# A change to a kernel

A Trainium2 kernel in raw Bass. Each change is traced through the code before it is run; then its result is given, and at the end why.

## The inputs

From the reference program:

~~~python
kernel_name = 'mk_adj_ffn_d1_adj_r2_b0a72b'
~~~

The reference program's inputs, by name, type and shape:

~~~text
x: float32 [64, 128, 256]
adj: float32 [64, 128, 128]
L0_gnn_Wv: float32 [256, 256]
L0_gnn_bv: float32 [256]
L0_gnn_aw: float32 [512, 1]
L0_gnn_ab: float32 [1]
L0_gnn_Wk: float32 [3, 256, 256]
L0_gnn_bk: float32 [3, 256]
L0_ffn_W_fc1: float32 [512, 256]
L0_ffn_b_fc1: float32 [512]
L0_ffn_W_in: float32 [2048, 512]
L0_ffn_conv_w: float32 [1024, 4]
L0_ffn_conv_b: float32 [1024]
L0_ffn_W_xproj: float32 [64, 1024]
L0_ffn_W_dt: float32 [1024, 32]
L0_ffn_b_dt: float32 [1024]
L0_ffn_A_log: float32 [1024, 16]
L0_ffn_D: float32 [1024]
L0_ffn_W_out: float32 [512, 1024]
L0_ffn_W_fc2: float32 [256, 512]
L0_ffn_b_fc2: float32 [256]
~~~

## The kernel

This version passes the check below. Parts that the changes do not touch are left out, as marked.

~~~python
from contextlib import ExitStack
import concourse.bass as bass
from concourse import mybir
F32 = mybir.dt.float32
ALU = mybir.AluOpType
ACT = mybir.ActivationFunctionType
BATCH, L, DIM = 64, 128, 256
P = 128
INNER = 1024
STATE = 16
RANK = 32
TAPS = 4
HID = 512
HOPS = 3
PAIR = 2
GROUPS = BATCH // PAIR
T = PAIR * L
KC = DIM // P
HC = HID // P
J = INNER // P
PROJ = RANK + 2 * STATE
SU = 4
Q = STATE // SU
U = J * Q
SLOTS = 4
EPS_LN = 1e-5
EPS_ROW = 1e-12
EARLY = (27, 29)
LATE = (2, 5, 9, 13, 17, 21)
Z_STEPS = (2, 3, 5, 7, 11, 13, 14, 15)
ACT_LEAD, POOL_LAG, PE_LAG = 2, 0, 1
def build(nc, x, adjT, w_inT, w_fc1, w_out, w_fc2T, w_vT, aw, bv, ab, wk, bk, b_fc1, conv_w, conv_b,
          w_xT, w_dtT, b_dt, a_log, skip, b_fc2, ident_in, out):
    bc_dram = nc.dram_tensor("bc_dram", [2, 2, STATE * T], F32).ap()
    x1_dram = nc.dram_tensor("x1_dram", [GROUPS, P, PAIR * DIM], F32).ap()
    with ExitStack() as ctx:
        def sb(name, shape):
            return ctx.enter_context(nc.sbuf_tensor(name, shape, F32))
        def sem(name):
            return ctx.enter_context(nc.semaphore(name))
        wxz = sb("wxz", [P, KC, 2 * INNER])
        wo = sb("wo", [P, J, DIM])
# ... lines 43 to 70 left out
        dbc = sb("dbc", [PROJ, T])
        xg = sb("xg", [P, PAIR, DIM])
        adjt = sb("adjt", [P, PAIR, L])
        xn = sb("xn", [P, PAIR, DIM])
# ... lines 75 to 86 left out
        def bank(name, shape):
            return ctx.enter_context(nc.psum_tensor(name, shape, F32))
        y_ps = bank("y_ps", [P, 2, 512])
# ... lines 90 to 98 left out
        def staged(*dims):
            n = 1
            for d in dims:
                n *= d
            v = stage[:, at[0]:at[0] + n]
            at[0] += n
            return v
        s_winT = staged(HC, 2 * INNER).rearrange("p (c e) -> p c e", c=HC)
        s_fc1 = staged(HC, DIM).rearrange("p (c e) -> p c e", c=HC)
# ... lines 108 to 116 left out
        s_alog = staged(J * STATE).rearrange("p (j s) -> p j s", j=J)
        names = """stands w_graph w_dense memsets reps_made attn_mm attn_made fold_mm folded bconv_made decay_exp decay_neg
        x_loaded adj_loaded stats aggr veps_made rstd_made normed transposed xT_made xnT_made
        e_mm e_biased e_leaky e_exp alpha_made u1_mm rowsum_eps rinv_made x1k_made u1T_mm u1T_made u2T_mm u2T_made
        h0_mm h_mm h0_made h_summed x1_made x1_stored x1_reloaded
        u_mm z_mm u_biased taps silu_u silu_z proj_mm dbc_made bc_stored b_loaded c_loaded
        dt_mm abs_relu soft_exp soft_ln delta_made du_made
        decays injected scanned c_times summed y_skip y_gated out_mm finished out_stored"""
        S = {n: sem(n) for n in names.split()}
        def wait(eng, name, value):
            if isinstance(value, int) and value <= 0:
                return
            eng.wait_ge(S[name], value)
        def stand(eng):
            eng.sem_inc(S["stands"], 1)
        def walk(eng, body, tail):
            body(eng, -2, 0, False, False, True)
            body(eng, -1, 1, False, True, True)
            body(eng, 0, 0, True, True, True)
            with eng.Fori(0, (GROUPS - 4) // 2) as i:
                body(eng, i * 2 + 1, 1, True, True, True)
                body(eng, i * 2 + 2, 0, True, True, True)
            body(eng, GROUPS - 3, 1, True, True, True)
            body(eng, GROUPS - 2, 0, True, True, False)
            body(eng, GROUPS - 1, 1, True, False, False)
            tail(eng, GROUPS, 0)
        def has_previous(k):
            return not (isinstance(k, int) and k <= 0)
        block = ctx.enter_context(nc.Block())
        GRAPH_LOADS = [
            (s_wvT, w_vT), (s_aw, aw), (s_bv, bv), (s_ab[64:65, :], ab), (ident[:, :], ident_in),
            (wks[:, :, :, :], wk), (rows[32:32 + HOPS, 0:DIM], bk), (rows[32:32 + HOPS, DIM:2 * DIM], bk),
        ]
        DENSE_LOADS = [
            (s_fc1, w_fc1), (s_winT, w_inT), (s_bfc1, b_fc1), (s_alog, a_log),
            (chan[:, 0:TAPS, :], conv_w), (chan[:, TAPS, :], conv_b), (chan[:, TAPS + 1, :], b_dt),
            (chan[:, TAPS + 2, :], skip), (wx[:, :, :], w_xT), (wdt, w_dtT), (s_wout, w_out), (s_fc2T, w_fc2T),
            (rows[64:65, 0:DIM], b_fc2), (rows[64:65, DIM:2 * DIM], b_fc2),
        ]
        FOLDS = KC * (2 * INNER // 512)
        @block.sync
        def _(sp):
            for dst, src in GRAPH_LOADS:
                sp.dma_start(dst, src).then_inc(S["w_graph"], 16)
            def body(sp, k, p, scan, dense, graph):
                g = k + 2
                if graph:
                    wait(sp, "x1_stored", 16 * g)
                    stand(sp)
                    wait(sp, "normed", 2 * g)
                    stand(sp)
                    sp.dma_start(xg[:, :, :], x[bass.ds(g * PAIR, PAIR)].rearrange("b t d -> t b d")
                                 if not isinstance(g, int) else
                                 x[g * PAIR:(g + 1) * PAIR].rearrange("b t d -> t b d")).then_inc(S["x_loaded"], 16)
                    wait(sp, "alpha_made", g)
                    stand(sp)
                    sp.dma_start(adjt[:, :, :], adjT[bass.ds(g * PAIR, PAIR)].rearrange("b j i -> j b i")
                                 if not isinstance(g, int) else
                                 adjT[g * PAIR:(g + 1) * PAIR].rearrange("b j i -> j b i")).then_inc(S["adj_loaded"], 16)
                if has_previous(k) and scan:
                    store_out(sp, k - 1)
                if scan:
                    wait(sp, "out_stored", 16 * k)
                    stand(sp)
                    sp.dma_start(last_x[:, :, :].rearrange("p b d -> p (b d)"),
                                 x1_dram[bass.ds(k, 1)].rearrange("a p n -> (a p) n")
                                 if not isinstance(k, int) else x1_dram[k]).then_inc(S["x1_reloaded"], 16)
                if dense:
                    g = k + 1
                    r = 1 - p
                    wait(sp, "dbc_made", g + 1)
                    stand(sp)
                    wait(sp, "b_loaded", 16 * g)
                    stand(sp)
                    sp.dma_start(bc_dram[r].rearrange("a (s t) -> (a s) t", s=STATE),
                                 dbc[RANK:PROJ, :]).then_inc(S["bc_stored"], 16)
                    wait(sp, "bc_stored", 16 * g + 16)
                    stand(sp)
                    wait(sp, "injected", U * (g - 1))
                    stand(sp)
                    sp.dma_start(bc[:, r, 0, :, :].rearrange("p s t -> p (s t)"),
                                 bc_dram[r, 0:1].to_broadcast([P, STATE * T])).then_inc(S["b_loaded"], 16)
                    wait(sp, "c_times", U * (g - 1))
                    stand(sp)
                    sp.dma_start(bc[:, r, 1, :, :].rearrange("p s t -> p (s t)"),
                                 bc_dram[r, 1:2].to_broadcast([P, STATE * T])).then_inc(S["c_loaded"], 16)
                if graph:
                    g = k + 2
                    wait(sp, "x1_made", g + 1)
                    stand(sp)
                    sp.dma_start(x1_dram[bass.ds(g, 1)].rearrange("a p n -> (a p) n")
                                 if not isinstance(g, int) else x1_dram[g],
                                 xg[:, :, :].rearrange("p b d -> p (b d)")).then_inc(S["x1_stored"], 16)
            def store_out(sp, g):
                wait(sp, "finished", g + 1)
                stand(sp)
                sp.dma_start(out[bass.ds(g * PAIR, PAIR)].rearrange("b t d -> t b d")
                             if not isinstance(g, int) else
                             out[g * PAIR:(g + 1) * PAIR].rearrange("b t d -> t b d"),
                             last_x[:, :, :]).then_inc(S["out_stored"], 16)
            def tail(sp, k, p):
                store_out(sp, k - 1)
                sp.wait_ge(S["out_stored"], 16 * GROUPS)
                sp.wait_ge(S["x1_stored"], 16 * GROUPS)
                sp.wait_ge(S["bc_stored"], 16 * GROUPS)
            walk(sp, body, tail)
        @block.gpsimd
        def _(pool):
            def body(pool, k, p, scan, dense, graph):
                r = 1 - p
                gd, gn = k + 1, k + 2
                for v in range(U):
                    if graph and v in (2, 26):
                        n = 2 * gn + (v == 26)
                        wait(pool, "aggr", n + 1)
                        stand(pool)
                        nc.gpsimd.tensor_scalar(veps[:, :], mv[:, :, 1], EPS_LN, None, ALU.add)\
                            .then_inc(S["veps_made"], 1)
                        wait(pool, "veps_made", n + 1)
                        nc.gpsimd.tensor_tensor(rstd[:, :], veps[:, :], halfs[:, :], ALU.pow)\
                            .then_inc(S["rstd_made"], 1)
                    if scan:
                        gate(pool, k, p, v)
                        if v >= POOL_LAG:
                            c_product(pool, k, p, v - POOL_LAG)
                        elif has_previous(k):
                            c_product(pool, k - 1, r, v + U - POOL_LAG)
                    if dense and v in EARLY:
                        step_size(pool, gd, r, EARLY.index(v))
                    if v in LATE and scan:
                        step_size(pool, k, p, len(EARLY) + LATE.index(v))
            def step_size(pool, g, r, j):
                if j == 0:
                    wait(pool, "soft_ln", g + 1)
                nc.gpsimd.tensor_tensor(delta[:, r, j, :], delta[:, r, j, :], du[:, r, j, :], ALU.add)\
                    .then_inc(S["delta_made"], 1)
                wait(pool, "delta_made", J * g + j + 1)
                nc.gpsimd.tensor_tensor(du[:, r, j, :], delta[:, r, j, :], u[:, r, j, :], ALU.mult)\
                    .then_inc(S["du_made"], 1)
            def gate(pool, k, p, v):
                if v % Q != 3:
                    return
                j = v // Q - 1
                if j < 0:
                    if not has_previous(k):
                        return
                    k, p, j = k - 1, 1 - p, J - 1
                wait(pool, "y_skip", J * k + j + 1)
                nc.gpsimd.tensor_tensor(zs[:, p, j, :], zs[:, p, j, :], yv[:, j % 2, :], ALU.mult)\
                    .then_inc(S["y_gated"], 1)
            def c_product(pool, k, p, v):
                if v == 0:
                    wait(pool, "c_loaded", 16 * k + 16)
                wait(pool, "scanned", U * k + v + 1)
                sl, q = v % SLOTS, v % Q
                nc.gpsimd.tensor_tensor(st[:, sl, :, :], st[:, sl, :, :], bc[:, p, 1, SU * q:SU * q + SU, :],
                                        ALU.mult).then_inc(S["c_times"], 1)
            def tail(pool, k, p):
                for v in range(POOL_LAG):
                    c_product(pool, k - 1, 1 - p, v + U - POOL_LAG)
                gate(pool, k, p, 3)
            walk(pool, body, tail)
        @block.scalar
        def _(act):
            for dst, src in DENSE_LOADS:
                act.dma_start(dst, src).then_inc(S["w_dense"], 16)
            act.wait_ge(S["attn_mm"], 1)
            nc.scalar.activation(wj_rep[:, :, :], g0[:, 0:KC * P].rearrange("p (c e) -> p c e", c=KC), ACT.Copy)
            nc.scalar.activation(wi_rep[:, :, :], g0[:, KC * P:2 * KC * P].rearrange("p (c e) -> p c e", c=KC),
                                 ACT.Copy)
            nc.scalar.activation(c0[:, :], g1[:, 0:1], ACT.Copy).then_inc(S["attn_made"], 1)
            def fold_out(act, v, first):
                if v == 1 and first:
                    act.wait_ge(S["w_dense"], 16 * len(DENSE_LOADS))
                    nc.scalar.activation(decay[:, :, :], s_alog, ACT.Exp).then_inc(S["decay_exp"], 1)
                    act.wait_ge(S["fold_mm"], 1)
                    nc.scalar.activation(bxz[:, :], y_ps[:, 0, 0:2 * J], ACT.Copy).then_inc(S["folded"], 1)
                n = v - 2 if first else FOLDS + v
                if not (0 <= n < FOLDS if first else n < FOLDS + J):
                    return
                act.wait_ge(S["fold_mm"], n + 2)
                if n < FOLDS:
                    c, e = n // (FOLDS // KC), n % (FOLDS // KC)
                    a = nc.scalar.activation(wxz[:, c, 512 * e:512 * e + 512], y_ps[:, n % 2, :], ACT.Copy)
                else:
                    a = nc.scalar.activation(wo[:, n - FOLDS, :], y_ps[:, n % 2, 0:DIM], ACT.Copy)
                a.then_inc(S["folded"], 1)
            def decays(act, k, p, v):
                j, q, sl = v // Q, v % Q, v % SLOTS
                if v == 0 and isinstance(k, int) and k == 0:
                    act.wait_ge(S["decay_neg"], 1)
                if q == 0:
                    wait(act, "delta_made", J * k + j + 1)
                wait(act, "scanned", U * k + v + 1 - SLOTS)
                for s in range(SU):
                    a = nc.scalar.activation(
                        dec[:, sl, s, :].rearrange("p (b t) -> p b t", b=PAIR)[:, :, 1:],
                        delta[:, p, j, :].rearrange("p (b t) -> p b t", b=PAIR)[:, :, 1:],
                        ACT.Exp, scale=decay[:, j, SU * q + s:SU * q + s + 1])
                a.then_inc(S["decays"], 1)
            def body(act, k, p, scan, dense, graph):
                r = 1 - p
                if scan:
                    for v in range(ACT_LEAD):
                        decays(act, k, p, v)
                for v in range(U):
                    if scan and v + ACT_LEAD < U:
                        decays(act, k, p, v + ACT_LEAD)
                    if dense:
                        dense_act(act, k + 1, r, v)
                    if not scan:
                        fold_out(act, v, not dense)
                    if graph:
                        graph_act(act, k + 2, p, v)
            def silu_half(act, g, r, h):
                b = slice(4 * h, 4 * h + 4)
                wait(act, "taps", (TAPS - 1) * (J * g + 4 * h + 4))
                nc.scalar.activation(u[:, r, b, :], u[:, r, b, :], ACT.Silu).then_inc(S["silu_u"], 1)
                wait(act, "z_mm", J * g + 4 * h + 4)
                wait(act, "out_mm", J * (g - 1))
                for j in range(4 * h, 4 * h + 4):
                    a = nc.scalar.activation(zs[:, r, j, :], z_ps[:, j % 4, :], ACT.Silu,
                                             bias=bxz[:, J + j:J + j + 1])
                a.then_inc(S["silu_z"], 1)
            def dense_act(act, g, r, v):
                if v % 2 == 1 and v < 2 * J:
                    j = v // 2
                    wait(act, "u_mm", J // 2 * g + j // 2 + 1)
                    wait(act, "taps", (TAPS - 1) * (J * g + j - 1))
                    nc.scalar.activation(upad[:, j % 2, :, TAPS - 1:],
                                         u_ps[:, j % 2, :].rearrange("p (b t) -> p b t", b=PAIR),
                                         ACT.Identity, bias=bxz[:, j:j + 1])
                    wait(act, "y_skip", J * (g - 2) + j + 1)
                    if isinstance(g, int) and g == 0 and j == 0:
                        act.wait_ge(S["bconv_made"], 2)
                    nc.scalar.activation(u[:, r, j, :], u_ps[:, j % 2, :], ACT.Identity, bias=bconv[:, j:j + 1],
                                         scale=chan[:, TAPS - 1, j:j + 1]).then_inc(S["u_biased"], 1)
                if v == 10:
                    silu_half(act, g, r, 0)
                if v == 18:
                    silu_half(act, g, r, 1)
                if v == 20:
                    wait(act, "proj_mm", g + 1)
                    wait(act, "bc_stored", 16 * g)
                    nc.scalar.activation(dbc[:, :], x_ps, ACT.Copy).then_inc(S["dbc_made"], 1)
                if 22 <= v < 22 + J // 2:
                    for j in range(2 * (v - 22), 2 * (v - 22) + 2):
                        wait(act, "dt_mm", J // 2 * g + j // 2 + 1)
                        if j == 0:
                            wait(act, "injected", U * (g - 1))
                        bias = chan[:, TAPS + 1, j:j + 1]
                        nc.scalar.activation(delta[:, r, j, :], d_ps[:, j % 4, :], ACT.Abs, bias=bias)
                        nc.scalar.activation(du[:, r, j, :], d_ps[:, j % 4, :], ACT.Relu, bias=bias)\
                            .then_inc(S["abs_relu"], 1)
                if v == 26:
                    wait(act, "abs_relu", J * g + J)
                    nc.scalar.activation(delta[:, r, :, :], delta[:, r, :, :], ACT.Exp, scale=-1.0)\
                        .then_inc(S["soft_exp"], 1)
                    wait(act, "soft_exp", g + 1)
                    nc.scalar.activation(delta[:, r, :, :], delta[:, r, :, :], ACT.Ln, bias=1.0)\
                        .then_inc(S["soft_ln"], 1)
            def graph_act(act, g, p, v):
                if v == 5:
                    wait(act, "transposed", 2 * g + 1)
                    nc.scalar.activation(xT[:, :, :].rearrange("p c t -> p (c t)"), g0[:, :], ACT.Copy)\
                        .then_inc(S["xT_made"], 1)
                if v == 7:
                    wait(act, "e_mm", g + 1)
                    nc.scalar.activation(att[:, :, :].rearrange("p b i -> p (b i)"), g0[:, 0:PAIR * L],
                                         ACT.Identity, bias=c0[:, 0:1]).then_inc(S["e_biased"], 1)
                if v == 9:
                    wait(act, "e_leaky", g + 1)
                    nc.scalar.activation(att[:, :, :], att[:, :, :], ACT.Exp).then_inc(S["e_exp"], 1)
                if v == 13:
                    wait(act, "rinv_made", g + 1)
                    for b in range(PAIR):
                        a = nc.scalar.activation(x1k[:, b, :], g0[:, b * DIM:(b + 1) * DIM], ACT.Copy,
                                                 scale=rinv[:, b:b + 1])
                    a.then_inc(S["x1k_made"], 1)
                if v == 14:
                    wait(act, "u1T_mm", g + 1)
                    nc.scalar.activation(u1T[:, :, :].rearrange("p c t -> p (c t)"), g1[:, :], ACT.Copy)\
                        .then_inc(S["u1T_made"], 1)
                if v == 16:
                    wait(act, "u2T_mm", g + 1)
                    nc.scalar.activation(u2T.rearrange("p c t -> p (c t)"), g0[:, :], ACT.Copy)\
                        .then_inc(S["u2T_made"], 1)
                if v == 21:
                    wait(act, "h0_mm", g + 1)
                    nc.scalar.activation(x1k[:, :, :].rearrange("p b d -> p (b d)"), g1[:, :], ACT.Copy)\
                        .then_inc(S["h0_made"], 1)
                if v == 29:
                    wait(act, "transposed", 2 * g + 2)
                    wait(act, "z_mm", J * (g - 1))
                    nc.scalar.activation(xnT[:, p, :, :].rearrange("p c t -> p (c t)"), g1[:, :], ACT.Copy)\
                        .then_inc(S["xnT_made"], 1)
            walk(act, body, lambda act, k, p: None)
        @block.tensor
        def _(pe):
            pe.wait_ge(S["w_graph"], 16 * len(GRAPH_LOADS))
            pe.wait_ge(S["reps_made"], 2)
            pe.wait_ge(S["memsets"], 2)
            for half in range(2):
                for c in range(KC):
                    for m in range(KC):
                        nc.tensor.matmul(g0[:, (half * KC + c) * P:(half * KC + c + 1) * P],
                                         s_wvT[:, m, c * P:(c + 1) * P], s_awrep[:, half * KC + m, :],
                                         start=(m == 0), stop=(m == KC - 1))
            for h in range(2 * KC):
                nc.tensor.matmul(g1[:, 0:1], s_bvrep[:, h % KC, :], s_aw[:, h:h + 1],
                                 start=(h == 0), stop=False)
            nc.tensor.matmul(g1[:, 0:1], one1, s_ab[64:65, :], start=False, stop=True).then_inc(S["attn_mm"], 1)
            pe.wait_ge(S["attn_made"], 1)
            def fold(pe, v, first):
                if v == 1 and first:
                    pe.wait_ge(S["w_dense"], 16 * len(DENSE_LOADS))
                    for j in range(2 * J):
                        for m in range(HC):
                            mm = nc.tensor.matmul(y_ps[:, 0, j:j + 1], s_winT[:, m, j * P:(j + 1) * P],
                                                  s_bfc1[:, m:m + 1], start=(m == 0), stop=(m == HC - 1))
                    mm.then_inc(S["fold_mm"], 1)
                n = v - 2 if first else FOLDS + v
                if not (0 <= n < FOLDS if first else n < FOLDS + J):
                    return
                pe.wait_ge(S["folded"], max(1, n))
                for m in range(HC):
                    if n < FOLDS:
                        c, e = n // (FOLDS // KC), n % (FOLDS // KC)
                        mm = nc.tensor.matmul(y_ps[:, n % 2, :], s_fc1[:, m, c * P:(c + 1) * P],
                                              s_winT[:, m, 512 * e:512 * e + 512],
                                              start=(m == 0), stop=(m == HC - 1))
                    else:
                        j = n - FOLDS
                        mm = nc.tensor.matmul(y_ps[:, n % 2, 0:DIM], s_wout[:, m, j * P:(j + 1) * P],
                                              s_fc2T[:, m, :], start=(m == 0), stop=(m == HC - 1))
                mm.then_inc(S["fold_mm"], 1)
            def body(pe, k, p, scan, dense, graph):
                r = 1 - p
                for v in range(U):
                    if dense:
                        dense_pe(pe, k + 1, r, v)
                    if not scan:
                        fold(pe, v, not dense)
                    if graph:
                        graph_pe(pe, k + 2, p, v)
                    if scan:
                        project_out(pe, k, p, v)
                        if v >= PE_LAG:
                            state_sum(pe, k, p, v - PE_LAG)
                        elif has_previous(k):
                            state_sum(pe, k - 1, r, v + U - PE_LAG)
            def state_sum(pe, k, p, v):
                j, q, sl = v // Q, v % Q, v % SLOTS
                wait(pe, "c_times", U * k + v + 1)
                if q == 0:
                    wait(pe, "y_skip", J * k + j - 1)
                    if isinstance(k, int) and k == 0 and j == 0:
                        pe.wait_ge(S["folded"], 1 + FOLDS + J)
                for s in range(SU):
                    mm = nc.tensor.matmul(y_ps[:, j % 2, 0:T], ident[:, :], st[:, sl, s, :],
                                          start=(q == 0 and s == 0), stop=(q == Q - 1 and s == SU - 1))
                mm.then_inc(S["summed"], 1)
            def project_out(pe, k, p, v):
                if v % Q != 1:
                    return
                j = v // Q - 2
                if j < 0:
                    if not has_previous(k):
                        return
                    k, p, j = k - 1, 1 - p, j + J
                if j == 0:
                    wait(pe, "finished", k)
                    nc.tensor.matmul(o_ps[:, :, :].rearrange("p b d -> p (b d)"), one1, bo_row,
                                     start=True, stop=False, skip_group_check=True)
                wait(pe, "y_gated", J * k + j + 1)
                for b in range(PAIR):
                    mm = nc.tensor.matmul(o_ps[:, b, :], zs[:, p, j, b * L:(b + 1) * L], wo[:, j, :],
                                          start=False, stop=(j == J - 1), skip_group_check=True)
                mm.then_inc(S["out_mm"], 1)
            def dense_pe(pe, g, r, v):
                if v % 4 == 0 and v < 2 * J:
                    wait(pe, "xnT_made", g + 1)
                    wait(pe, "u_biased", J * g + v // 2)
                    if v == 0:
                        wait(pe, "dbc_made", g)
                        if isinstance(g, int) and g == 0:
                            pe.wait_ge(S["folded"], 1 + FOLDS)
                    for j in (v // 2, v // 2 + 1):
                        for c in range(KC):
                            mm = nc.tensor.matmul(u_ps[:, j % 2, :], wxz[:, c, j * P:(j + 1) * P],
                                                  xnT[:, r, c, :], start=(c == 0), stop=(c == KC - 1))
                    mm.then_inc(S["u_mm"], 1)
                if v in Z_STEPS:
                    j = Z_STEPS.index(v)
                    if j == 0:
                        wait(pe, "abs_relu", J * g)
                    wait(pe, "silu_z", 2 * g + j // 4)
                    for c in range(KC):
                        mm = nc.tensor.matmul(z_ps[:, j % 4, :], wxz[:, c, INNER + j * P:INNER + (j + 1) * P],
                                              xnT[:, r, c, :], start=(c == 0), stop=(c == KC - 1))
                    mm.then_inc(S["z_mm"], 1)
                if v in (17, 19):
                    h = int(v == 19)
                    wait(pe, "silu_u", 2 * g + h + 1)
                    if h == 0:
                        wait(pe, "u_biased", J * g + J)
                    for j in range(4 * h, 4 * h + 4):
                        mm = nc.tensor.matmul(x_ps, wx[:, j, :], u[:, r, j, :], start=(j == 0), stop=(j == J - 1))
                    if h == 1:
                        mm.then_inc(S["proj_mm"], 1)
                if 21 <= v < 21 + J // 2:
                    m = v - 21
                    wait(pe, "dbc_made", g + 1)
                    if m == 0:
                        wait(pe, "silu_z", 2 * g + 2)
                    if m >= 2:
                        wait(pe, "abs_relu", J * g + 2 * m - 2)
                    for j in (2 * m, 2 * m + 1):
                        mm = nc.tensor.matmul(d_ps[:, j % 4, :], wdt[:, j * P:(j + 1) * P], dbc[0:RANK, :],
                                              start=True, stop=True)
                    mm.then_inc(S["dt_mm"], 1)
            def graph_pe(pe, g, p, v):
                if v == 4 or v == 28:
                    second = v == 28
                    dst = g1 if second else g0
                    wait(pe, "normed", 2 * g + 1 + second)
                    if second:
                        wait(pe, "h0_made", g + 1)
                    else:
                        wait(pe, "h_summed", g)
                    for c in range(KC):
# ... lines 548 to 551 left out
                if v == 6:
                    wait(pe, "xT_made", g + 1)
                    for b in range(PAIR):
                        for c in range(KC):
                            cols = xT[:, c, b * L:(b + 1) * L]
                            nc.tensor.matmul(g0[:, b * L:(b + 1) * L], wi_rep[:, c, :], cols,
                                             start=(c == 0), stop=False)
                            mm = nc.tensor.matmul(g0[:, b * L:(b + 1) * L], cols, wj_rep[:, c, :],
                                                  start=False, stop=(c == KC - 1))
                    mm.then_inc(S["e_mm"], 1)
                if v == 11:
                    wait(pe, "alpha_made", g + 1)
                    wait(pe, "xnT_made", g)
                    for b in range(PAIR):
                        nc.tensor.matmul(g0[:, b * DIM:(b + 1) * DIM], att[:, b, :], xn[:, b, :],
                                         start=True, stop=True)
                    for b in range(PAIR):
                        mm = nc.tensor.matmul(g1[:, b:b + 1], att[:, b, :], one_col[:, 0:1], start=True, stop=True)
                    mm.then_inc(S["u1_mm"], 1)
                if v == 13:
                    wait(pe, "rinv_made", g + 1)
                    for c in range(KC):
                        for b in range(PAIR):
                            mm = nc.tensor.matmul(g1[:, c * T + b * L:c * T + (b + 1) * L],
                                                  xn[:, b, c * P:(c + 1) * P], att[:, b, :], start=True, stop=True)
                    mm.then_inc(S["u1T_mm"], 1)
                if v == 15:
                    wait(pe, "x1k_made", g + 1)
                    for c in range(KC):
                        for b in range(PAIR):
                            mm = nc.tensor.matmul(g0[:, c * T + b * L:c * T + (b + 1) * L],
                                                  x1k[:, b, c * P:(c + 1) * P], att[:, b, :], start=True, stop=True)
                    mm.then_inc(S["u2T_mm"], 1)
                if v in (16, 18):
# ... lines 586 to 604 left out
            def tail(pe, k, p):
                for v in range(Q + 2):
                    project_out(pe, k, p, v)
                    if v < PE_LAG:
                        state_sum(pe, k - 1, 1 - p, v + U - PE_LAG)
            walk(pe, body, tail)
        @block.vector
        def _(dve):
# ... lines 613 to 617 left out
            nc.vector.memset(upad[:, :, :, :], 0.0).then_inc(S["memsets"], 1)
            dve.wait_ge(S["w_graph"], 16 * len(GRAPH_LOADS))
            nc.vector.tensor_copy(s_awrep, s_aw[:, :, None].to_broadcast([P, 2 * KC, P])).then_inc(S["reps_made"], 1)
            nc.vector.tensor_copy(s_bvrep, s_bv[:, :, None].to_broadcast([P, KC, P])).then_inc(S["reps_made"], 1)
            def inject(dve, k, p, v):
                j, q, sl = v // Q, v % Q, v % SLOTS
                if v == 0:
                    wait(dve, "b_loaded", 16 * k + 16)
                if q == 0:
                    wait(dve, "du_made", J * k + j + 1)
                wait(dve, "summed", U * k + v + 1 - SLOTS)
                nc.vector.tensor_tensor(st[:, sl, :, :], du[:, p, j, None, :].to_broadcast([P, SU, T]),
                                        bc[:, p, 0, SU * q:SU * q + SU, :], ALU.mult).then_inc(S["injected"], 1)
            def scan_unit(dve, k, p, v):
                sl = v % SLOTS
                wait(dve, "decays", U * k + v + 1)
                wait(dve, "injected", U * k + v + 1)
                flat = st[:, sl, :, :].rearrange("p s t -> p (s t)")
                nc.vector.tensor_tensor_scan(flat, dec[:, sl, :, :].rearrange("p s t -> p (s t)"), flat, 0.0,
                                             ALU.mult, ALU.add).then_inc(S["scanned"], 1)
            def skip_term(dve, k, p, v):
                if v % Q != 2:
                    return
                j = v // Q - 1
                if j < 0:
                    if not has_previous(k):
                        return
                    k, p, j = k - 1, 1 - p, J - 1
                wait(dve, "summed", U * k + Q * (j + 1))
                wait(dve, "y_gated", J * k + j - 1)
                nc.vector.scalar_tensor_tensor(yv[:, j % 2, :], u[:, p, j, :], chan[:, TAPS + 2, j:j + 1],
                                               y_ps[:, j % 2, 0:T], ALU.mult, ALU.add).then_inc(S["y_skip"], 1)
            def finish(dve, k):
                wait(dve, "out_mm", J * k + J)
                wait(dve, "x1_reloaded", 16 * k + 16)
                nc.vector.tensor_tensor(last_x[:, :, :], o_ps[:, :, :], last_x[:, :, :], ALU.add)\
                    .then_inc(S["finished"], 1)
            def tap(dve, g, r, v, second):
                if not 2 <= v < 2 * J + 2:
                    return
                j = v // 2 - 1
                m = 2 * (v % 2) + second
                n = (TAPS - 1) * (J * g + j) + m
                if m == TAPS - 1:
                    return
                dst = u[:, r, j, :].rearrange("p (b t) -> p b t", b=PAIR)
                if m == 0:
                    wait(dve, "u_biased", J * g + j + 1)
                else:
                    wait(dve, "taps", n)
                nc.vector.scalar_tensor_tensor(dst, upad[:, j % 2, :, m:m + L], chan[:, m, j:j + 1], dst,
                                               ALU.mult, ALU.add).then_inc(S["taps"], 1)
            def graph_dve(dve, g, v, late):
                if (v, late) in ((1, 0), (25, 0)):
                    second = v == 25
                    if second:
                        wait(dve, "x1_made", g + 1)
                    else:
                        wait(dve, "x_loaded", 16 * g + 16)
                    for b in range(PAIR):
                        a = nc.vector.bn_stats(bstat[:, b, :], xg[:, b, :])
                    a.then_inc(S["stats"], 1)
                if (v, late) in ((1, 1), (25, 1)):
                    second = v == 25
                    wait(dve, "stats", 2 * g + 1 + second)
                    stand(dve)
                    for b in range(PAIR):
                        a = nc.vector.bn_aggr(mv[:, b, :], bstat[:, b, :])
                    a.then_inc(S["aggr"], 1)
                if (v, late) in ((3, 0), (27, 0)):
                    second = v == 27
                    wait(dve, "rstd_made", 2 * g + 1 + second)
                    if second:
                        wait(dve, "h_mm", g + 1)
                    else:
                        wait(dve, "transposed", 2 * g)
                    for b in range(PAIR):
                        a = nc.vector.tensor_scalar(xn[:, b, :], xg[:, b, :], mv[:, b, 0:1], rstd[:, b:b + 1],
                                                    ALU.subtract, ALU.mult)
                    a.then_inc(S["normed"], 1)
                if (v, late) == (8, 0):
                    wait(dve, "e_biased", g + 1)
                    nc.vector.scalar_tensor_tensor(att[:, :, :], att[:, :, :], 0.2, att[:, :, :],
                                                   ALU.mult, ALU.max).then_inc(S["e_leaky"], 1)
                if (v, late) == (10, 0):
                    wait(dve, "e_exp", g + 1)
                    wait(dve, "adj_loaded", 16 * g + 16)
                    nc.vector.tensor_tensor(att[:, :, :], att[:, :, :], adjt[:, :, :], ALU.mult)\
                        .then_inc(S["alpha_made"], 1)
                if (v, late) == (12, 0):
                    wait(dve, "u1_mm", g + 1)
                    nc.vector.tensor_scalar(rowsum[:, :], g1[:, 0:PAIR], EPS_ROW, None, ALU.add)\
                        .then_inc(S["rowsum_eps"], 1)
                    wait(dve, "rowsum_eps", g + 1)
                    nc.vector.reciprocal(rinv[:, :], rowsum[:, :]).then_inc(S["rinv_made"], 1)
                if (v, late) == (24, 0):
                    wait(dve, "h0_made", g + 1)
                    wait(dve, "h_mm", g + 1)
                    for b in range(PAIR):
                        a = nc.vector.scalar_tensor_tensor(x1k[:, b, :], g0[:, b * DIM:(b + 1) * DIM],
                                                           rinv[:, b:b + 1], x1k[:, b, :], ALU.mult, ALU.add)
                    a.then_inc(S["h_summed"], 1)
                if (v, late) == (24, 1):
                    wait(dve, "h_summed", g + 1)
                    nc.vector.scalar_tensor_tensor(xg[:, :, :], x1k[:, :, :], 0.0, xg[:, :, :],
                                                   ALU.max, ALU.add).then_inc(S["x1_made"], 1)
            def body(dve, k, p, scan, dense, graph):
                r = 1 - p
                if dense and not scan:
                    dve.wait_ge(S["decay_exp"], 1)
                    nc.vector.tensor_scalar(decay[:, :, :], decay[:, :, :], -1.0, None, ALU.mult)\
                        .then_inc(S["decay_neg"], 1)
                    dve.wait_ge(S["folded"], 1)
                    nc.vector.tensor_tensor(bconv[:, :], bxz[:, 0:J], chan[:, TAPS - 1, :], ALU.mult)\
                        .then_inc(S["bconv_made"], 1)
                    dve.wait_ge(S["bconv_made"], 1)
                    nc.vector.tensor_tensor(bconv[:, :], bconv[:, :], chan[:, TAPS, :], ALU.add)\
                        .then_inc(S["bconv_made"], 1)
                if scan:
                    inject(dve, k, p, 0)
                for v in range(U):
                    if dense:
                        tap(dve, k + 1, r, v, 0)
                    if scan and v + 1 < U:
                        inject(dve, k, p, v + 1)
                    if dense:
                        tap(dve, k + 1, r, v, 1)
                    if graph:
                        graph_dve(dve, k + 2, v, 0)
                    if scan:
                        scan_unit(dve, k, p, v)
                        skip_term(dve, k, p, v)
                        if v == 7 and has_previous(k):
                            finish(dve, k - 1)
                    if graph:
                        graph_dve(dve, k + 2, v, 1)
            def tail(dve, k, p):
                skip_term(dve, k, p, 2)
                finish(dve, k - 1)
            walk(dve, body, tail)
def kernel(**inputs):
    import numpy as np
    import concourse.bacc as bacc
    from concourse.bass_utils import run_bass_kernel_spmd
    a = {n: np.asarray(v) for n, v in inputs.items()}
    def chunks(w):
        return w.reshape(w.shape[0] // P, P, *w.shape[1:]).swapaxes(0, 1)
    g, f = "L0_gnn_", "L0_ffn_"
    ins = {
# ... lines 767 to 776 left out
    }
    nc = bacc.Bacc("TRN2", target_bir_lowering=False, num_devices=1, dynamic_dma_scratch_size=1024)
    arrays, args = {}, {}
    for name, v in ins.items():
        v = np.ascontiguousarray(v)
        arrays[name + "_dram"] = v
        args[name] = nc.dram_tensor(name + "_dram", v.shape, mybir.dt.from_np(v.dtype), kind="ExternalInput").ap()
    out = nc.dram_tensor("out_dram", (BATCH, L, DIM), F32, kind="ExternalOutput").ap()
    build(nc, **args, out=out)
    r = run_bass_kernel_spmd(nc, [arrays], core_ids=[0])
    return r.results[0]["out_dram"]
~~~

## The check

Each version is built for the chip and then run in the instruction-level simulator with its race detector on. The run must end, and the outputs must be finite and agree with the reference within bounds. A version can fail by a data race, a semaphore race, a deadlock, NaN or inf, wrong values, a read of memory that it has not written, or a refusal by the build. The simulator fills memory that was never written with NaN and refuses most reads of bytes that still belong to an earlier tile.

## Change 1, to the kernel above

~~~diff
--- before.py
+++ after.py
@@ -27,6 +27,7 @@
 EPS_ROW = 1e-12
 EARLY = (27, 29)
 LATE = (2, 5, 9, 13, 17, 21)
+TURN = 10
 Z_STEPS = (2, 3, 5, 7, 11, 13, 14, 15)
 ACT_LEAD, POOL_LAG, PE_LAG = 2, 0, 1
 def build(nc, x, adjT, w_inT, w_fc1, w_out, w_fc2T, w_vT, aw, bv, ab, wk, bk, b_fc1, conv_w, conv_b,
@@ -130,16 +131,21 @@
         def stand(eng):
             eng.sem_inc(S["stands"], 1)
         def walk(eng, body, tail):
-            body(eng, -2, 0, False, False, True)
-            body(eng, -1, 1, False, True, True)
-            body(eng, 0, 0, True, True, True)
+            body(eng, -3, 1, False, False, False, True)
+            body(eng, -2, 0, False, False, True, True)
+            body(eng, -1, 1, False, True, True, True)
+            body(eng, 0, 0, True, True, True, True)
             with eng.Fori(0, (GROUPS - 4) // 2) as i:
-                body(eng, i * 2 + 1, 1, True, True, True)
-                body(eng, i * 2 + 2, 0, True, True, True)
-            body(eng, GROUPS - 3, 1, True, True, True)
-            body(eng, GROUPS - 2, 0, True, True, False)
-            body(eng, GROUPS - 1, 1, True, False, False)
+                body(eng, i * 2 + 1, 1, True, True, True, True)
+                body(eng, i * 2 + 2, 0, True, True, True, True)
+            body(eng, GROUPS - 3, 1, True, True, True, False)
+            body(eng, GROUPS - 2, 0, True, True, False, False)
+            body(eng, GROUPS - 1, 1, True, False, False, False)
             tail(eng, GROUPS, 0)
+        def graph_step(k, p, v, ends, begins):
+            if v < TURN:
+                return (k + 2, p, v + U - TURN) if ends else None
+            return (k + 3, 1 - p, v - TURN) if begins else None
         def has_previous(k):
             return not (isinstance(k, int) and k <= 0)
         block = ctx.enter_context(nc.Block())
@@ -158,9 +164,16 @@
         def _(sp):
             for dst, src in GRAPH_LOADS:
                 sp.dma_start(dst, src).then_inc(S["w_graph"], 16)
-            def body(sp, k, p, scan, dense, graph):
-                g = k + 2
-                if graph:
+            def body(sp, k, p, scan, dense, ends, begins):
+                if ends:
+                    g = k + 2
+                    wait(sp, "x1_made", g + 1)
+                    stand(sp)
+                    sp.dma_start(x1_dram[bass.ds(g, 1)].rearrange("a p n -> (a p) n")
+                                 if not isinstance(g, int) else x1_dram[g],
+                                 xg[:, :, :].rearrange("p b d -> p (b d)")).then_inc(S["x1_stored"], 16)
+                g = k + 3
+                if begins:
                     wait(sp, "x1_stored", 16 * g)
                     stand(sp)
                     wait(sp, "normed", 2 * g)
@@ -200,13 +213,6 @@
                     stand(sp)
                     sp.dma_start(bc[:, r, 1, :, :].rearrange("p s t -> p (s t)"),
                                  bc_dram[r, 1:2].to_broadcast([P, STATE * T])).then_inc(S["c_loaded"], 16)
-                if graph:
-                    g = k + 2
-                    wait(sp, "x1_made", g + 1)
-                    stand(sp)
-                    sp.dma_start(x1_dram[bass.ds(g, 1)].rearrange("a p n -> (a p) n")
-                                 if not isinstance(g, int) else x1_dram[g],
-                                 xg[:, :, :].rearrange("p b d -> p (b d)")).then_inc(S["x1_stored"], 16)
             def store_out(sp, g):
                 wait(sp, "finished", g + 1)
                 stand(sp)
@@ -222,12 +228,13 @@
             walk(sp, body, tail)
         @block.gpsimd
         def _(pool):
-            def body(pool, k, p, scan, dense, graph):
+            def body(pool, k, p, scan, dense, ends, begins):
                 r = 1 - p
-                gd, gn = k + 1, k + 2
+                gd = k + 1
                 for v in range(U):
-                    if graph and v in (2, 26):
-                        n = 2 * gn + (v == 26)
+                    gs = graph_step(k, p, v, ends, begins)
+                    if gs and gs[2] in (2, 26):
+                        n = 2 * gs[0] + (gs[2] == 26)
                         wait(pool, "aggr", n + 1)
                         stand(pool)
                         nc.gpsimd.tensor_scalar(veps[:, :], mv[:, :, 1], EPS_LN, None, ALU.add)\
@@ -286,15 +293,16 @@
                                  ACT.Copy)
             nc.scalar.activation(c0[:, :], g1[:, 0:1], ACT.Copy).then_inc(S["attn_made"], 1)
             def fold_out(act, v, first):
-                if v == 1 and first:
+                if v == TURN and first:
                     act.wait_ge(S["w_dense"], 16 * len(DENSE_LOADS))
                     nc.scalar.activation(decay[:, :, :], s_alog, ACT.Exp).then_inc(S["decay_exp"], 1)
-                    act.wait_ge(S["fold_mm"], 1)
+                if v == U - 1 and first:
+                    act.wait_ge(S["fold_mm"], FOLDS + 1)
                     nc.scalar.activation(bxz[:, :], y_ps[:, 0, 0:2 * J], ACT.Copy).then_inc(S["folded"], 1)
-                n = v - 2 if first else FOLDS + v
+                n = v - TURN if first else FOLDS + v
                 if not (0 <= n < FOLDS if first else n < FOLDS + J):
                     return
-                act.wait_ge(S["fold_mm"], n + 2)
+                act.wait_ge(S["fold_mm"], n + 1 if first else n + 2)
                 if n < FOLDS:
                     c, e = n // (FOLDS // KC), n % (FOLDS // KC)
                     a = nc.scalar.activation(wxz[:, c, 512 * e:512 * e + 512], y_ps[:, n % 2, :], ACT.Copy)
@@ -314,7 +322,7 @@
                         delta[:, p, j, :].rearrange("p (b t) -> p b t", b=PAIR)[:, :, 1:],
                         ACT.Exp, scale=decay[:, j, SU * q + s:SU * q + s + 1])
                 a.then_inc(S["decays"], 1)
-            def body(act, k, p, scan, dense, graph):
+            def body(act, k, p, scan, dense, ends, begins):
                 r = 1 - p
                 if scan:
                     for v in range(ACT_LEAD):
@@ -324,10 +332,11 @@
                         decays(act, k, p, v + ACT_LEAD)
                     if dense:
                         dense_act(act, k + 1, r, v)
-                    if not scan:
-                        fold_out(act, v, not dense)
-                    if graph:
-                        graph_act(act, k + 2, p, v)
+                    if not scan and not dense:
+                        fold_out(act, v, not ends)
+                    gs = graph_step(k, p, v, ends, begins)
+                    if gs:
+                        graph_act(act, *gs)
             def silu_half(act, g, r, h):
                 b = slice(4 * h, 4 * h + 4)
                 wait(act, "taps", (TAPS - 1) * (J * g + 4 * h + 4))
@@ -428,17 +437,19 @@
             nc.tensor.matmul(g1[:, 0:1], one1, s_ab[64:65, :], start=False, stop=True).then_inc(S["attn_mm"], 1)
             pe.wait_ge(S["attn_made"], 1)
             def fold(pe, v, first):
-                if v == 1 and first:
-                    pe.wait_ge(S["w_dense"], 16 * len(DENSE_LOADS))
+                if v == U - 1 and first:
+                    pe.wait_ge(S["folded"], FOLDS)
                     for j in range(2 * J):
                         for m in range(HC):
                             mm = nc.tensor.matmul(y_ps[:, 0, j:j + 1], s_winT[:, m, j * P:(j + 1) * P],
                                                   s_bfc1[:, m:m + 1], start=(m == 0), stop=(m == HC - 1))
                     mm.then_inc(S["fold_mm"], 1)
-                n = v - 2 if first else FOLDS + v
+                n = v - TURN if first else FOLDS + v
                 if not (0 <= n < FOLDS if first else n < FOLDS + J):
                     return
-                pe.wait_ge(S["folded"], max(1, n))
+                if n == 0:
+                    pe.wait_ge(S["w_dense"], 16 * len(DENSE_LOADS))
+                wait(pe, "folded", n - 1 if first else n)
                 for m in range(HC):
                     if n < FOLDS:
                         c, e = n // (FOLDS // KC), n % (FOLDS // KC)
@@ -450,15 +461,16 @@
                         mm = nc.tensor.matmul(y_ps[:, n % 2, 0:DIM], s_wout[:, m, j * P:(j + 1) * P],
                                               s_fc2T[:, m, :], start=(m == 0), stop=(m == HC - 1))
                 mm.then_inc(S["fold_mm"], 1)
-            def body(pe, k, p, scan, dense, graph):
+            def body(pe, k, p, scan, dense, ends, begins):
                 r = 1 - p
                 for v in range(U):
                     if dense:
                         dense_pe(pe, k + 1, r, v)
-                    if not scan:
-                        fold(pe, v, not dense)
-                    if graph:
-                        graph_pe(pe, k + 2, p, v)
+                    if not scan and not dense:
+                        fold(pe, v, not ends)
+                    gs = graph_step(k, p, v, ends, begins)
+                    if gs:
+                        graph_pe(pe, *gs)
                     if scan:
                         project_out(pe, k, p, v)
                         if v >= PE_LAG:
@@ -721,13 +733,13 @@
                     wait(dve, "h_summed", g + 1)
                     nc.vector.scalar_tensor_tensor(xg[:, :, :], x1k[:, :, :], 0.0, xg[:, :, :],
                                                    ALU.max, ALU.add).then_inc(S["x1_made"], 1)
-            def body(dve, k, p, scan, dense, graph):
+            def body(dve, k, p, scan, dense, ends, begins):
                 r = 1 - p
                 if dense and not scan:
                     dve.wait_ge(S["decay_exp"], 1)
                     nc.vector.tensor_scalar(decay[:, :, :], decay[:, :, :], -1.0, None, ALU.mult)\
                         .then_inc(S["decay_neg"], 1)
-                    dve.wait_ge(S["folded"], 1)
+                    dve.wait_ge(S["folded"], FOLDS + 1)
                     nc.vector.tensor_tensor(bconv[:, :], bxz[:, 0:J], chan[:, TAPS - 1, :], ALU.mult)\
                         .then_inc(S["bconv_made"], 1)
                     dve.wait_ge(S["bconv_made"], 1)
@@ -742,15 +754,16 @@
                         inject(dve, k, p, v + 1)
                     if dense:
                         tap(dve, k + 1, r, v, 1)
-                    if graph:
-                        graph_dve(dve, k + 2, v, 0)
+                    gs = graph_step(k, p, v, ends, begins)
+                    if gs:
+                        graph_dve(dve, gs[0], gs[2], 0)
                     if scan:
                         scan_unit(dve, k, p, v)
                         skip_term(dve, k, p, v)
                         if v == 7 and has_previous(k):
                             finish(dve, k - 1)
-                    if graph:
-                        graph_dve(dve, k + 2, v, 1)
+                    if gs:
+                        graph_dve(dve, gs[0], gs[2], 1)
             def tail(dve, k, p):
                 skip_term(dve, k, p, 2)
                 finish(dve, k - 1)
~~~

### Trace

1. The diff in its order.
   - `TURN = 10` is new.
   - `walk` gains a body at k=-3, and flag `graph` splits into `ends`/`begins`. `graph_step` is new.
   - SP: the x1 store (`x1_made`, `x1_stored`, `xg`, `x1_dram`) moves to the head of the body, and the loads of `xg`/`adjt` serve g=k+3.
   - Pool: `veps`/`rstd` follow `graph_step`.
   - ACT: `fold_out` has new steps, `bxz` is copied at v=31, and the `fold_mm` counts change.
   - ACT and PE bodies: `fold` runs only where neither scan nor dense is set.
   - PE `fold`: the bias sums move to v=31, and the `folded` waits change (`y_ps` banks 0 and 1).
   - DVE: `bconv` waits for `folded` at FOLDS+1, and graph steps are shifted.

2. Group coverage. `begins` is true for k=-3..28 (the loop ends at k=28), so g=0..31 begin. `ends` is true for k=-2..29, so g=0..31 end. Steps 0..21 of group g run at k=g-3, v=10..31, and steps 22..31 at k=g-2, v=0..9. Each step runs once per group, in order.

3. Parity: `xnT[:, p]` is written at graph step 29, which lies in the `ends` half with (k+2, p), so parity equals that of g. The other half passes 1-p for k+3. Dense reads `xnT[:, r]` for g=k+1 with r=1-p, which matches. The overwrite guard is `wait(act, "z_mm", J * (g - 1))`, which counts groups 0..g-2, the earlier owner of that half; it suffices after the shift too.

4. SP, middle trip k=10. It waits for `x1_made` 13 (DVE, v=2 late) and stores x1 of group 12. The load of x for g=13 waits for `x1_stored` 208, which covers groups 0..12, and for `normed` 26, whose last increment is group 12's step 27 at v=5. DVE needs this x at v=11. `alpha_made` 13 came at k=9, v=20. SP then reaches `store_out`, needing `finished` 10 from DVE v=7. No cycle. At k=-3 the waits are for 0 and `wait` skips them.

5. Reload of `x1_dram[31]` at k=31: the last `x1_stored` wait before it is 16*31 at k=28, and the store of group 31 goes out at k=29. The old text likewise had no wait for 512 before the tail. Shared-queue DMAs are not ordered by the queue alone, as the Trainium skill's DMA page (DMA: Bandwidth & Descriptors) says, so this pair stays a blemish, but the change moves the store earlier and removes no wait for it.

6. Can the shifted steps deadlock? Middle trip: DVE v=11 stats and aggr, Pool v=12 `rstd_made`, DVE v=13 normed, PE v=14 transposed, ACT v=15 xT, PE v=16 e_mm, ACT v=17 e_biased, DVE v=18 e_leaky, ACT v=19 exp, DVE v=20 alpha, PE v=21 u1, DVE v=22 rinv, ACT v=23 x1k, PE v=25 u2T, ACT v=26. Pool before v=12 needs `scanned` of unit 11, issued before DVE's late aggr. ACT at v=17 needs `scanned` for unit 15 in `decays(19)`; DVE at v=18 is past it. `silu_half` at v=18 needs taps finished at DVE v=17. ACT v=20 needs `proj_mm` from PE v=19, whose wait is `silu_u` from ACT v=18. No ring appears. Second half: aggr at v=3, Pool at v=4, DVE at v=5, PE at v=6, ACT at v=7; again forward only.

7. First fold pass, k=-3. FOLDS = 2*4 = 8, so n=0..7 at v=10..17. PE n=0 waits for `w_dense`; n waits for `folded` n-1. ACT's copy of n raises `folded` to n+1. Bank n%2 was last used by n-2, whose copy gives n-1: exactly enough. `fold_mm` is n+1 after n, and ACT waits for n+1. Good through `fold_mm` 8 and `folded` 8.

8. Bias, k=-3, v=31. PE waits `folded` 8, writes `y_ps[:, 0, j:j + 1]` for 16 columns, `fold_mm` becomes 9. ACT waits for `fold_mm` FOLDS+1 = 9, copies `y_ps[:, 0, 0:2 * J]` to `bxz`, and raises `folded` to 9. DVE's `bconv` wait for 9 covers `bxz`.

9. Second pass, k=-2, v=0: n = 8+0 = 8. PE executes `wait(pe, "folded", n-1 if first else n)`, a wait for 8, then writes `y_ps[:, n % 2, :]`, bank 0, all 512 columns. Does 8 prove that the `bxz` copy has read bank 0? No: 8 is the value after the copy of n=7, and the bias matmuls already waited for it. The copy of the bias is increment 9. The wait is already met when PE reaches it. The old form put the bias first, so `max(1, n)` covered it for n=0.

10. Could another wait stand between? After the bias, PE runs graph step 21 at v=31, then at k=-2, v=0 calls `fold` before `graph_pe` step 22. The only printed ACT event after the `bxz` copy and before n=8's own copy is `h0_made` (step 21). PE's printed wait for `h0_made` is at step 28, that is v=6. Lines of `graph_pe` for the steps after 16 are partly left out; nothing printed shows a wait at step 21. The w_dense wait and the stage data are already past. ACT can also lag: its copy waits for `fold_mm` 9, then reads, while PE may start n=8 directly. Hence a TensorE write and a ScalarE read in bank 0, same partitions and columns 0..15, with nothing ordering them. The Trainium skill's PSUM page says such an overlap in bank and quadrant is a collision and the reads can be wrong.

11. Remaining counts. n=9 waits for 9, bank 1, last copied at 8: safe. n=10 waits for 10, which is n=8's copy: safe. ACT for n=8 waits `fold_mm` 10, correct. The end value is `folded` 17 = 1+FOLDS+J, matching `state_sum`. `dense_pe` at g=0 waits for 9, covering all of `wxz`. `decay_exp` now comes at k=-3 and DVE reads it at k=-1. Operand forms and sizes are unchanged, so there is nothing new for the build to refuse.

12. Weighing. Coverage, parity, SP order and the cross-engine chain hold. The uncovered place is the fold of n=8 over the bias sums in `y_ps` bank 0: the wait is one short. It occurs in the prologue, before any output, and would be met first as an unordered write and read. If values were also damaged, the race would still be reported earlier. The forecast is a data race, the remaining doubt being an unseen wait in `graph_pe`.

Verdict before the run: it fails with a data race (chance of passing: 7 in 100).

### Result

The version failed with a data race.

~~~text
PsumBankConflict: PSUM bank conflict (core 0): Activation READ(y_ps) and the earlier PE WRITE(y_ps) both use PSUM bank 0, partitions 0-31, and nothing orders them: the earlier instruction is PE instruction #148 and engine Activation is only synchronized with PE instructions through #144.
Prior Instruction I-3374 :  PE Matmult out=[dt.float32@y_ps_set:[[1024, 128], [1, 256]]] in=[dt.float32@bc_set+14080:[[16384, 128], [1, 256]], dt.float32@bc_set+12288:[[16384, 128], [1, 128]]] start_tensor_calc=False stop_tensor_calc=True tile_size=(128, 128) tile_position=(0, 0)  update:S[fold_mm]++1
Current Instruction I-1288 : ACT Activation wait:S[fold_mm]>=9 out=[dt.float32@bxz_set:[[16, 128], [1, 16]]] in=[dt.float32@y_ps_set:[[1024, 128], [1, 16]], 0, 1, 0] func=ActivationFunctionType.Copy  update:S[folded]++1
~~~

## Trying a fix

Steps 8 to 10 name this fault. The current ACT read of 16 columns, with `fold_mm` >= 9, is the `bxz` copy; the earlier PE write of 256 columns (`0:DIM`, not step 9's 512) is fold n=8. Its wait for `folded` 8 must become 9.

~~~diff
--- before.py
+++ after.py
@@ -450,5 +450,5 @@
                 if n == 0:
                     pe.wait_ge(S["w_dense"], 16 * len(DENSE_LOADS))
-                wait(pe, "folded", n - 1 if first else n)
+                wait(pe, "folded", n - 1 if first else max(FOLDS + 1, n))
                 for m in range(HC):
                     if n < FOLDS:
~~~

In the second pass n=8 and n=9 now wait for `folded` 9, the `bxz` copy, and n=10 to 15 wait for n as before. ACT raises 9 after `fold_mm` 9, which PE gives before n=8, so no cycle arises. Final counts stay 17 and 17. The remaining risk is a second fault hidden behind the first: the graph steps now overlap other dense and scan steps, and some buffers and `graph_pe` lines are left out. A pass is likely. Chance of passing: 86 in 100.

The patched version passed the check.

The pass confirms that the wait for `folded` 9 orders n=8 after the copy into `bxz`; the patched version was not run on a chip. The patch cures the fault and keeps the change whole. It gives up only the unsafe overlap of that copy with n=8. For the reload of `x1_dram[31]` (step 5), a wait for `x1_stored` 512 before it would make the order explicit.

## Why change 1 failed

The rule comes from the message and from the Trainium skill's page on PSUM: a TensorE write and a ScalarE read in one bank and quadrant need an order between them, and a colliding reader mostly gets wrong data. So the values could be wrong on a chip as well (not run), and an early write could also replace the bias sums before they are read.

Before the change the bias copy was the first increment. At n=8 the same wait for 8 then proved the bias copy and the copies of n=0..6, bank 0's last user among them.

The trace in hindsight. The forecast of a data race was right, and step 9 decided it. Step 9 is false in one detail, "bank 0, all 512 columns": n=8 is not below FOLDS, so the write is `0:DIM`, 256 columns. The overlap with columns 0..15 stands.

Step 10 rested partly on left-out `graph_pe` lines; the message settles that doubt, since it finds nothing ordering the pair. Step 5 is right that before the reload of `x1_dram[31]` the waits for `x1_stored` reach only 16*31, but it leaves out the wait for `out_stored` 16*31 just before that reload. That wait counts the store of `last_x` for group 30, which is issued after the x1 store of group 31. Both stores have 128 partitions and so use all 16 DMA engines, and each engine's semaphore increment lands only after that engine's earlier writes. The full count therefore orders the x1 store before the reload indirectly, so the blemish is a missing direct wait and not a shown race.

To carry over. When a change moves one increment of a shared counting semaphore from first to last, recount which event each later wait value proves, above all at the first reuse of the PSUM bank that the moved event reads.
